# A change to a kernel

A Trainium2 kernel in Tile. Each change is traced through the code before it is run; then its result is given, and at the end why.

## The inputs

From the reference program:

~~~python
kernel_name = 'mk_xattn_ffn_d1_seqx_r2_a8d380'
~~~

The reference program's inputs, by name, type and shape:

~~~text
x: float32 [2, 1024, 2048]
ctx_4096: float32 [2, 2048, 2048]
L0_xattn_x1_scale: float32 [1]
L0_xattn_x1_zp: float32 [1]
L0_xattn_x2_scale: float32 [1]
L0_xattn_x2_zp: float32 [1]
L0_ffn_gate: float32 [8, 16]
L0_ffn_kernel: float32 [2048, 2048]
L0_ffn_bias: float32 [2048]
L0_ffn_lora_A: float32 [16, 32, 2048]
L0_ffn_lora_B: float32 [16, 2048, 32]
L0_ffn_lora_A_shared: float32 [32, 2048]
L0_ffn_lora_B_shared: float32 [2048, 32]
~~~

## The kernel

This version passes the check below.

~~~python
from collections import deque
from contextlib import ExitStack
import concourse.bass as bass
import concourse.tile as tile
from concourse import mybir
from concourse.bass import ds
from concourse.masks import make_identity
from concourse._compat import with_exitstack
F32 = mybir.dt.float32
BF16 = mybir.dt.bfloat16
AF = mybir.ActivationFunctionType
ALU = mybir.AluOpType
AX = mybir.AxisListType
PSUM = bass.MemoryType.PSUM
P = 128
EPS = 1e-5
QMIN, QMAX = 0.0, 255.0
MAGIC = 12582912.0
CENTRE = 128.0
@with_exitstack
def tile_quant_xattn_then_lora_ffn(
    ctx: ExitStack,
    tc: tile.TileContext,
    x: bass.AP,
    ctx_in: bass.AP,
    x1_scale: bass.AP,
    x1_zp: bass.AP,
    x2_scale: bass.AP,
    x2_zp: bass.AP,
    gate: bass.AP,
    w: bass.AP,
    bias: bass.AP,
    lora_a: bass.AP,
    lora_bt: bass.AP,
    a_sh: bass.AP,
    b_sh: bass.AP,
    out: bass.AP,
):
    nc = tc.nc
    B, S, D = x.shape
    KT = D // P
    MT = S // P
    NB = 512
    NN = D // NB
    GB, NL = gate.shape
    R = lora_a.shape[0] // NL
    NC = NL * R // P
    Q = P // R
    GPB = GB // B
    GT = B * S // GB
    MG = GT // P
    H = D // 2
    KH = KT // 2
    RS = 3 * R + 1
    const = ctx.enter_context(tc.tile_pool(name="const", bufs=1))
    work = ctx.enter_context(tc.tile_pool(name="work", bufs=2))
    small = ctx.enter_context(tc.tile_pool(name="small", bufs=4))
    ps_acc = ctx.enter_context(tc.tile_pool(name="ps_acc", bufs=4, space=PSUM))
    ps_t = ctx.enter_context(tc.tile_pool(name="ps_t", bufs=2, space=PSUM))
    ps_m = ctx.enter_context(tc.tile_pool(name="ps_m", bufs=2, space=PSUM))
    y = [const.tile([P, D], F32, tag=f"y{m}", name=f"y{m}") for m in range(MT)]
    zT = [const.tile([P, KT, GT], F32, tag=f"zT{g}", name=f"zT{g}") for g in range(GPB)]
    c1T = [t.bitcast(BF16) for t in zT]
    slot = [const.tile([P, 2, NB], F32, tag=f"slot{i}", name=f"slot{i}") for i in range(8)]
    c2 = [t.rearrange("p k n -> p (k n)").bitcast(BF16).rearrange("p (k n) -> p k n", n=NB) for t in slot]
    stream = [const.tile([P, 2 * NB], F32, tag=f"stream{i}", name=f"stream{i}") for i in range(2)]
    acat = const.tile([P, KT, 5 * R], F32, tag="acat", name="acat")
    bp = const.tile([RS, 2, NB], F32, tag="bp", name="bp")
    axT = const.tile([RS, GPB, GT], F32, tag="axT", name="axT")
    gmat = const.tile([P, NC, GPB, R], F32, tag="gmat", name="gmat")
    st1 = const.tile([P, MT, NN, 6], F32, tag="st1", name="st1")
    st2 = const.tile([P, MT, NN, 6], F32, tag="st2", name="st2")
    r_s = const.tile([P, MT], F32, tag="r_s", name="r_s")
    own_row = [(0, R), (R, 2 * R)]
    sh_row = [2 * R, 0]
    a_col = [0, 2 * R]
    def raw_src(b, n, r):
        return "raw", ctx_in[b, ds(2 * r * P, 2 * P), ds(n * NB, NB)].rearrange("(k p) n -> p k n", p=P)
    def a_src(i):
        return "lora", lora_a[:, ds(i * 2 * P, 2 * P)].rearrange("(c p) i -> p c i", p=P)
    def b_src(n, h):
        return "lora", lora_bt[:, ds(n * NB + h * 2 * P, 2 * P)].rearrange("(c p) i -> p c i", p=P)
    todo = deque()
    for b in range(B):
        for n in range(NN):
            todo.extend(raw_src(b, n, r) for r in range(KT // 2))
            if n > 0:
                todo.extend(a_src(2 * (n - 1) + h) for h in range(2))
        todo.extend(a_src(2 * (NN - 1) + h) for h in range(2))
        for n in range(NN):
            todo.extend(b_src(n, h) for h in range(2))
    loaded = deque()
    n_loads = 0
    def load_next():
        nonlocal n_loads
        if todo:
            kind, src = todo.popleft()
            k = 2 if kind == "raw" else NC
            t = stream[n_loads % 2].rearrange("p (k n) -> p k n", k=k)
            nc.sync.dma_start(out=t, in_=src)
            loaded.append(t)
            n_loads += 1
    def load_x(b, m):
        nc.sync.dma_start(out=y[m], in_=x[b, ds(m * P, P), :])
    def load_w(n, j):
        nc.sync.dma_start(
            out=slot[j],
            in_=w[ds(2 * j * P, 2 * P), ds(n * NB, NB)].rearrange("(k p) n -> p k n", p=P),
        )
    load_x(0, 0)
    load_next()
    load_next()
    sc = const.tile([P, 4], F32, tag="sc", name="sc")
    for i, s in enumerate((x1_scale, x1_zp, x2_scale, x2_zp)):
        nc.scalar.dma_start(out=sc[:, i : i + 1], in_=s.partition_broadcast(P))
    s1, z1, s2, z2 = (sc[:, i : i + 1] for i in range(4))
    inv = const.tile([P, 2], F32, tag="inv", name="inv")
    nc.vector.reciprocal(inv[:, 0:1], s1)
    nc.vector.reciprocal(inv[:, 1:2], s2)
    inv1, inv2 = inv[:, 0:1], inv[:, 1:2]
    k_s = const.tile([P, 6], F32, tag="k_s", name="k_s")
    s12, d1, d2, d1s, d2s, kdd = (k_s[:, i : i + 1] for i in range(6))
    nc.vector.tensor_mul(s12, s1, s2)
    nc.vector.tensor_scalar(d1, z1, -1.0, CENTRE, ALU.mult, ALU.add)
    nc.vector.tensor_scalar(d2, z2, -1.0, CENTRE, ALU.mult, ALU.add)
    nc.vector.tensor_mul(d1s, d1, s12)
    nc.vector.tensor_mul(d2s, d2, s12)
    nc.vector.scalar_tensor_tensor(kdd, d1s, float(D), d2, ALU.mult, ALU.mult)
    ident = const.tile([P, P], F32, tag="ident", name="ident")
    make_identity(nc, ident)
    ident_h = const.tile([P, P], BF16, tag="ident_h", name="ident_h")
    nc.gpsimd.tensor_copy(ident_h, ident)
    ones_h = const.tile([P, P], BF16, tag="ones_h", name="ones_h")
    nc.gpsimd.memset(ones_h, 1.0)
    n_magic = const.tile([P, 1], F32, tag="n_magic", name="n_magic")
    nc.gpsimd.memset(n_magic, -MAGIC)
    n_centre = const.tile([P, 1], F32, tag="n_centre", name="n_centre")
    nc.gpsimd.memset(n_centre, -CENTRE)
    m_ad = const.tile([P, Q], F32, tag="m_ad", name="m_ad")
    nc.vector.tensor_reduce(m_ad, ident.rearrange("p (q r) -> p q r", r=R), AX.X, ALU.add)
    m_rk = const.tile([P, R], F32, tag="m_rk", name="m_rk")
    nc.vector.tensor_reduce(m_rk, ident.rearrange("p (q r) -> p r q", r=R), AX.X, ALU.add)
    gate_b = const.tile([P, GB, NC, Q], F32, tag="gate_b", name="gate_b")
    nc.scalar.dma_start(
        out=gate_b.rearrange("p b c q -> p (b c q)"),
        in_=gate.rearrange("b n -> (b n)").partition_broadcast(P),
    )
    gval = const.tile([P, GB, NC], F32, tag="gval", name="gval")
    nc.vector.tensor_scalar(gval, gate_b[:, :, :, 0], m_ad[:, 0:1], None, ALU.mult)
    for q in range(1, Q):
        nc.vector.scalar_tensor_tensor(gval, gate_b[:, :, :, q], m_ad[:, q : q + 1], gval, ALU.mult, ALU.add)
    nc.scalar.dma_start(out=acat[:, :, 2 * R : 3 * R], in_=a_sh)
    nc.gpsimd.memset(axT[0 : 3 * R], 0.0)
    nc.gpsimd.memset(axT[3 * R : RS], 1.0)
    def norm_stats(stats, name):
        mv = small.tile([P, 2], F32, tag="mv", name=f"mv_{name}")
        nc.vector.bn_aggr(mv, stats.rearrange("p n s -> p (n s)"))
        ve = small.tile([P, 1], F32, tag="ve", name=f"ve_{name}")
        nc.vector.tensor_scalar_add(ve, mv[:, 1:2], EPS)
        sd = small.tile([P, 1], F32, tag="sd", name=f"sd_{name}")
        nc.scalar.activation(sd, ve, AF.Sqrt)
        r0 = small.tile([P, 1], F32, tag="r0", name=f"r0_{name}")
        nc.vector.reciprocal(r0, sd)
        t = small.tile([P, 1], F32, tag="nt", name=f"nt_{name}")
        nc.vector.scalar_tensor_tensor(t, ve, r0, r0, ALU.mult, ALU.mult)
        nc.vector.tensor_scalar(t, t, -0.5, 1.5, ALU.mult, ALU.add)
        rstd = small.tile([P, 1], F32, tag="rstd", name=f"rstd_{name}")
        nc.vector.tensor_mul(rstd, r0, t)
        return mv[:, 0:1], rstd
    def prep_x(b, m):
        nm = f"{b}_{m}"
        g, tok = m // MG, ds((m % MG) * P, P)
        for n in range(NN):
            nc.vector.bn_stats(st1[:, m, n, :], y[m][:, ds(n * NB, NB)])
        mean, rstd = norm_stats(st1[:, m], f"a{nm}")
        rsum = small.tile([P, 2], F32, tag="rsum", name=f"rsum_{nm}")
        for h in range(2):
            t = work.tile([P, H], F32, tag="t", name=f"t_{nm}_{h}")
            nc.vector.tensor_scalar(t, y[m][:, ds(h * H, H)], mean, rstd, ALU.subtract, ALU.mult)
            nc.vector.tensor_scalar(t, t, inv1, z1, ALU.mult, ALU.add)
            nc.vector.tensor_scalar(t, t, QMAX, MAGIC, ALU.min, ALU.add)
            q1 = work.tile([P, H], BF16, tag="q1", name=f"q1_{nm}_{h}")
            nc.scalar.activation(q1, t, AF.Relu, bias=n_magic, accum_out=rsum[:, h : h + 1])
            pt = ps_t.tile([P, KH, P], BF16, tag="pt", name=f"pt_{nm}_{h}")
            for k in range(KH):
                nc.tensor.transpose(pt[:, k, :], q1[:, ds(k * P, P)], ident_h)
            nc.scalar.activation(c1T[g][:, ds(h * KH, KH), tok], pt, AF.Identity, bias=n_centre)
        r_c = small.tile([P, 1], F32, tag="r_c", name=f"r_c_{nm}")
        nc.vector.tensor_scalar(r_c, rsum[:, 0:1], rsum[:, 1:2], -CENTRE * D, ALU.add, ALU.add)
        nc.vector.tensor_mul(r_s[:, m : m + 1], r_c, d2s)
    def quantise(n, r):
        t = loaded.popleft()
        nc.vector.tensor_scalar(t, t, inv2, z2, ALU.mult, ALU.add)
        nc.vector.tensor_scalar(t, t, QMAX, MAGIC, ALU.min, ALU.add)
        nc.vector.tensor_scalar(
            c2[4 * (n % 2) + r // 2][:, ds(2 * (r % 2), 2), :],
            t,
            MAGIC + QMIN,
            MAGIC + CENTRE,
            ALU.max,
            ALU.subtract,
        )
        load_next()
    def column_term(b, n):
        pc = ps_m.tile([P, NB], F32, tag="pm", name=f"pc_{b}_{n}")
        for k in range(KT):
            nc.tensor.matmul(
                pc, ones_h, c2[4 * (n % 2) + k // 4][:, k % 4, :], start=(k == 0), stop=(k == KT - 1)
            )
        col = work.tile([P, NB], F32, tag="col", name=f"col_{b}_{n}", bufs=1)
        nc.vector.tensor_scalar(col, pc, d1s, kdd, ALU.mult, ALU.add)
        return col
    def xattn_tile(b, n, m, col):
        g, cols = m // MG, ds(n * NB, NB)
        tok = ds((m % MG) * P, P)
        pa = ps_acc.tile([P, NB], F32, tag="acc", name=f"pa_{b}_{n}_{m}")
        for k in range(KT):
            nc.tensor.matmul(
                pa,
                c1T[g][:, k, tok],
                c2[4 * (n % 2) + k // 4][:, k % 4, :],
                start=(k == 0),
                stop=(k == KT - 1),
            )
        yb = y[m][:, cols]
        nc.vector.scalar_tensor_tensor(yb, col, r_s[:, m : m + 1], yb, ALU.add, ALU.add)
        nc.vector.scalar_tensor_tensor(yb, pa, s12, yb, ALU.mult, ALU.add)
        nc.vector.bn_stats(st2[:, m, n, :], yb)
    def lora_a_step(b, i):
        t = loaded.popleft()
        pa = ps_m.tile([P, 2, GPB * R], F32, tag="pm", name=f"pla_{b}_{i}")
        for j in range(2):
            for c in range(NC):
                nc.tensor.matmul(
                    pa[:, j, :],
                    t[:, c, ds(j * P, P)],
                    gmat[:, c].rearrange("p b r -> p (b r)"),
                    start=(c == 0),
                    stop=(c == NC - 1),
                )
        for pr in range(2):
            nc.scalar.copy(
                acat[:, ds(2 * i, 2), ds(3 * pr * R, 2 * R)], pa[:, :, ds(2 * pr * R, 2 * R)]
            )
        load_next()
    def lora_b_step(b, n):
        pb = ps_m.tile([P, NB], F32, tag="pm", name=f"plb_{b}_{n}")
        for h in range(2):
            t = loaded.popleft()
            for c in range(NC):
                nc.tensor.matmul(
                    pb[:, ds(h * 2 * P, 2 * P)],
                    gmat[:, c].rearrange("p b r -> p (b r)"),
                    t[:, c, :],
                    start=(c == 0),
                    stop=(c == NC - 1),
                )
            load_next()
        cols = ds(n * NB, NB)
        for g in range(GPB):
            pr, row = g // 2, own_row[g // 2][g % 2]
            nc.scalar.copy(bp[row : row + R, pr, :], pb[g * R : (g + 1) * R, :])
        for pr in range(2):
            nc.sync.dma_start(out=bp[sh_row[pr] : sh_row[pr] + R, pr, :], in_=b_sh[:, cols])
            nc.sync.dma_start(out=bp[3 * R : RS, pr, :], in_=bias[cols].unsqueeze(0))
    def prep_z(b, m):
        nm = f"{b}_{m}"
        g, tok = m // MG, ds((m % MG) * P, P)
        mean, rstd = norm_stats(st2[:, m], f"z{nm}")
        for h in range(2):
            t = work.tile([P, H], F32, tag="t", name=f"z_{nm}_{h}")
            nc.vector.tensor_scalar(t, y[m][:, ds(h * H, H)], mean, rstd, ALU.subtract, ALU.mult)
            for u in range(2):
                pt = ps_t.tile([P, 4, P], F32, tag="pt", name=f"ptz_{nm}_{h}_{u}")
                for k in range(4):
                    nc.tensor.transpose(pt[:, k, :], t[:, ds((4 * u + k) * P, P)], ident)
                nc.scalar.copy(zT[g][:, ds(h * KH + 4 * u, 4), tok], pt)
    def lora_ax(b, g):
        pr = g // 2
        px = ps_m.tile([3 * R, GT], F32, tag="pm", name=f"px_{b}_{g}")
        for k in range(KT):
            nc.tensor.matmul(
                px, acat[:, k, ds(a_col[pr], 3 * R)], zT[g][:, k, :], start=(k == 0), stop=(k == KT - 1)
            )
        for row in (own_row[pr][g % 2], sh_row[pr]):
            nc.scalar.copy(axT[row : row + R, g, :], px[row : row + R, :])
    def ffn_tile(b, n, m):
        g, cols = m // MG, ds(n * NB, NB)
        tok = ds((m % MG) * P, P)
        pf = ps_acc.tile([P, NB], F32, tag="acc", name=f"pf_{b}_{n}_{m}")
        for k in range(KT):
            nc.tensor.matmul(pf, zT[g][:, k, tok], slot[k // 2][:, k % 2, :], start=(k == 0), stop=False)
        nc.tensor.matmul(pf, axT[:, g, tok], bp[:, g // 2, :], start=False, stop=True)
        yb = y[m][:, cols]
        nc.vector.tensor_add(yb, pf, yb)
        nc.gpsimd.dma_start(out=out[b, ds(m * P, P), cols], in_=yb)
    NR = KT // 2
    for b in range(B):
        for c in range(NC):
            for g in range(GPB):
                nc.gpsimd.tensor_scalar_mul(gmat[:, c, g, :], m_rk, gval[:, b * GPB + g, c : c + 1])
        if b == 0:
            prep_x(0, 0)
        for r in range(NR):
            quantise(0, r)
            if b == 0 and r + 1 < MT:
                load_x(0, r + 1)
        for n in range(NN):
            if n > 0:
                for h in range(2):
                    lora_a_step(b, 2 * (n - 1) + h)
            col = column_term(b, n)
            for m in range(MT):
                if n == 0 and b == 0 and m > 0:
                    prep_x(0, m)
                xattn_tile(b, n, m, col)
                if n + 1 < NN:
                    quantise(n + 1, m)
                elif m > 2:
                    prep_z(b, m - 3)
                if n == NN - 1 and m == 0:
                    for j in range(4):
                        load_w(0, j)
        for j in range(4, 8):
            load_w(0, j)
        for h in range(2):
            lora_a_step(b, 2 * (NN - 1) + h)
        for n in range(NN):
            lora_b_step(b, n)
            for m in range(MT):
                if n == 0:
                    if m < 3:
                        prep_z(b, MT - 3 + m)
                    if m % MG == 0:
                        lora_ax(b, m // MG)
                ffn_tile(b, n, m)
                if n == NN - 1 and b + 1 < B:
                    load_x(b + 1, m)
                    if m > 1:
                        prep_x(b + 1, m - 2)
            if n + 1 < NN:
                for j in range(8):
                    load_w(n + 1, j)
        if b + 1 < B:
            for m in range(MT - 2, MT):
                prep_x(b + 1, m)
_OUTS = [((2, 1024, 2048), "float32")]
def _arrays(inputs):
    import numpy as np
    def a(name):
        return np.asarray(inputs[name])
    la, lb = a("L0_ffn_lora_A"), a("L0_ffn_lora_B")
    n, r, d = la.shape
    return {
        "x": a("x"),
        "ctx": a("ctx_4096"),
        "x1_scale": a("L0_xattn_x1_scale"),
        "x1_zp": a("L0_xattn_x1_zp"),
        "x2_scale": a("L0_xattn_x2_scale"),
        "x2_zp": a("L0_xattn_x2_zp"),
        "gate": a("L0_ffn_gate"),
        "w": a("L0_ffn_kernel"),
        "bias": a("L0_ffn_bias"),
        "lora_a": la.reshape(n * r, d),
        "lora_bt": lb.transpose(0, 2, 1).reshape(n * r, lb.shape[1]),
        "a_sh": a("L0_ffn_lora_A_shared").T.reshape(d // P, P, r).transpose(1, 0, 2),
        "b_sh": a("L0_ffn_lora_B_shared").T,
    }
def kernel(**inputs):
    import numpy as _np
    import concourse.bacc as _bacc
    import concourse.tile as _tile
    from concourse import mybir as _mybir
    from concourse.bass_utils import run_bass_kernel_spmd as _run
    nc = _bacc.Bacc("TRN2", target_bir_lowering=False, num_devices=1)
    arrays, args = {}, []
    for name, a in _arrays(inputs).items():
        a = _np.ascontiguousarray(a)
        arrays[f"in_{name}_dram"] = a
        args.append(nc.dram_tensor(f"in_{name}_dram", a.shape, _mybir.dt.from_np(a.dtype), kind="ExternalInput").ap())
    for i, (shape, dtype) in enumerate(_OUTS):
        dt = _mybir.dt.from_np(_np.dtype(dtype))
        args.append(nc.dram_tensor(f"out_{i}_dram", shape, dt, kind="ExternalOutput").ap())
    with _tile.TileContext(nc) as tc:
        tile_quant_xattn_then_lora_ffn(tc, *args)
    r = _run(nc, [arrays], core_ids=[0])
    got = tuple(r.results[0][f"out_{i}_dram"] for i in range(len(_OUTS)))
    return got[0]
~~~

## The check

Each version is built for the chip and then run in the instruction-level simulator with its race detector on. The run must end, and the outputs must be finite and agree with the reference within bounds. A version can fail by a data race, a semaphore race, a deadlock, NaN or inf, wrong values, a read of memory that it has not written, or a refusal by the build. The simulator fills memory that was never written with NaN and refuses most reads of bytes that still belong to an earlier tile. Tile gives a tile its slot at its first write; tiles of one tag take their slots in the order in which the code first writes them, while other ready work may be reordered; a deadlock over slots is found when the kernel is built.

## Change 1, to the kernel above

~~~diff
--- before.py
+++ after.py
@@ -12,11 +12,37 @@
 ALU = mybir.AluOpType
 AX = mybir.AxisListType
 PSUM = bass.MemoryType.PSUM
+DRAM = bass.MemoryType.DRAM
 P = 128
 EPS = 1e-5
 QMIN, QMAX = 0.0, 255.0
 MAGIC = 12582912.0
 CENTRE = 128.0
+OUTER = [
+    ([(0, 0, 1)], [(0, 1, 1), (1, 1, -1)], [(0, 1, 1), (1, 1, 1)]),
+    ([(0, 0, 1), (0, 1, 1)], [(1, 1, 1)], [(0, 1, 1), (0, 0, -1)]),
+    ([(0, 1, 1), (1, 1, -1)], [(1, 0, 1), (1, 1, 1)], [(0, 0, 1)]),
+    ([(0, 0, 1), (1, 1, 1)], [(0, 0, 1), (1, 1, 1)], [(0, 0, 1), (1, 1, 1)]),
+    ([(1, 1, 1)], [(1, 0, 1), (0, 0, -1)], [(1, 0, 1), (0, 0, 1)]),
+    ([(1, 0, 1), (1, 1, 1)], [(0, 0, 1)], [(1, 0, 1), (1, 1, -1)]),
+    ([(1, 0, 1), (0, 0, -1)], [(0, 0, 1), (0, 1, 1)], [(1, 1, 1)]),
+]
+INNER = [
+    ("a11", "b11", "u", True, (0, 0)),
+    ("a12", "b21", "w", True, (0, 0)),
+    ("s2", "t2", "u", False, (1, 0)),
+    ("s3", "t3", "v", True, (1, 1)),
+    ("s1", "t1", "u", False, (1, 1)),
+    ("a22", "t4", "v", False, (1, 0)),
+    ("s4", "b22", "u", False, (0, 1)),
+]
+class Bufs:
+    def __init__(self, tiles):
+        self.spare = deque(tiles)
+    def take(self):
+        return self.spare.popleft()
+    def give(self, t):
+        self.spare.append(t)
 @with_exitstack
 def tile_quant_xattn_then_lora_ffn(
     ctx: ExitStack,
@@ -51,19 +77,17 @@
     MG = GT // P
     H = D // 2
     KH = KT // 2
+    KQ = KT // 4
     RS = 3 * R + 1
     const = ctx.enter_context(tc.tile_pool(name="const", bufs=1))
-    work = ctx.enter_context(tc.tile_pool(name="work", bufs=2))
     small = ctx.enter_context(tc.tile_pool(name="small", bufs=4))
-    ps_acc = ctx.enter_context(tc.tile_pool(name="ps_acc", bufs=4, space=PSUM))
-    ps_t = ctx.enter_context(tc.tile_pool(name="ps_t", bufs=2, space=PSUM))
+    ps_acc = ctx.enter_context(tc.tile_pool(name="ps_acc", bufs=3, space=PSUM))
     ps_m = ctx.enter_context(tc.tile_pool(name="ps_m", bufs=2, space=PSUM))
-    y = [const.tile([P, D], F32, tag=f"y{m}", name=f"y{m}") for m in range(MT)]
-    zT = [const.tile([P, KT, GT], F32, tag=f"zT{g}", name=f"zT{g}") for g in range(GPB)]
-    c1T = [t.bitcast(BF16) for t in zT]
-    slot = [const.tile([P, 2, NB], F32, tag=f"slot{i}", name=f"slot{i}") for i in range(8)]
-    c2 = [t.rearrange("p k n -> p (k n)").bitcast(BF16).rearrange("p (k n) -> p k n", n=NB) for t in slot]
-    stream = [const.tile([P, 2 * NB], F32, tag=f"stream{i}", name=f"stream{i}") for i in range(2)]
+    dram = ctx.enter_context(tc.tile_pool(name="dram", bufs=1, space=DRAM))
+    y = [const.tile([P, MG, D], F32, tag=f"y{g}", name=f"y{g}") for g in range(GPB)]
+    big = Bufs([const.tile([P, KQ, NB], F32, tag=f"big{i}", name=f"big{i}") for i in range(9)])
+    lit = Bufs([const.tile([P, KQ, GT], F32, tag=f"lit{i}", name=f"lit{i}") for i in range(10)])
+    q1b = [const.tile([P, H], BF16, tag=f"q1b{i}", name=f"q1b{i}") for i in range(2)]
     acat = const.tile([P, KT, 5 * R], F32, tag="acat", name="acat")
     bp = const.tile([RS, 2, NB], F32, tag="bp", name="bp")
     axT = const.tile([RS, GPB, GT], F32, tag="axT", name="axT")
@@ -71,9 +95,18 @@
     st1 = const.tile([P, MT, NN, 6], F32, tag="st1", name="st1")
     st2 = const.tile([P, MT, NN, 6], F32, tag="st2", name="st2")
     r_s = const.tile([P, MT], F32, tag="r_s", name="r_s")
+    colt = const.tile([P, NB], F32, tag="colt", name="colt")
+    zs = [
+        [[dram.tile([P, KQ, GT], F32, tag=f"zs{b}{g}{q}", name=f"zs{b}{g}{q}") for q in range(4)] for g in range(GPB)]
+        for b in range(B)
+    ]
     own_row = [(0, R), (R, 2 * R)]
     sh_row = [2 * R, 0]
     a_col = [0, 2 * R]
+    def bf(t, n):
+        return t.rearrange("p k n -> p (k n)").bitcast(BF16).rearrange("p (k n) -> p k n", n=n)
+    def flat(t):
+        return t.rearrange("p k n -> p (k n)")
     def raw_src(b, n, r):
         return "raw", ctx_in[b, ds(2 * r * P, 2 * P), ds(n * NB, NB)].rearrange("(k p) n -> p k n", p=P)
     def a_src(i):
@@ -90,23 +123,17 @@
         for n in range(NN):
             todo.extend(b_src(n, h) for h in range(2))
     loaded = deque()
-    n_loads = 0
     def load_next():
-        nonlocal n_loads
         if todo:
             kind, src = todo.popleft()
-            k = 2 if kind == "raw" else NC
-            t = stream[n_loads % 2].rearrange("p (k n) -> p k n", k=k)
+            buf = lit.take()
+            t = flat(buf).rearrange("p (k n) -> p k n", k=2 if kind == "raw" else NC)
             nc.sync.dma_start(out=t, in_=src)
-            loaded.append(t)
-            n_loads += 1
+            loaded.append((buf, t))
+    def next_loaded():
+        return loaded.popleft()
     def load_x(b, m):
-        nc.sync.dma_start(out=y[m], in_=x[b, ds(m * P, P), :])
-    def load_w(n, j):
-        nc.sync.dma_start(
-            out=slot[j],
-            in_=w[ds(2 * j * P, 2 * P), ds(n * NB, NB)].rearrange("(k p) n -> p k n", p=P),
-        )
+        nc.sync.dma_start(out=y[m // MG][:, m % MG, :], in_=x[b, ds(m * P, P), :])
     load_x(0, 0)
     load_next()
     load_next()
@@ -167,67 +194,68 @@
         rstd = small.tile([P, 1], F32, tag="rstd", name=f"rstd_{name}")
         nc.vector.tensor_mul(rstd, r0, t)
         return mv[:, 0:1], rstd
-    def prep_x(b, m):
+    def halves(buf):
+        f = flat(buf)
+        return f[:, 0:H], f[:, H : 2 * H]
+    def prep_x(b, m, c1T, wk):
         nm = f"{b}_{m}"
         g, tok = m // MG, ds((m % MG) * P, P)
+        ym = y[g][:, m % MG, :]
         for n in range(NN):
-            nc.vector.bn_stats(st1[:, m, n, :], y[m][:, ds(n * NB, NB)])
+            nc.vector.bn_stats(st1[:, m, n, :], ym[:, ds(n * NB, NB)])
         mean, rstd = norm_stats(st1[:, m], f"a{nm}")
         rsum = small.tile([P, 2], F32, tag="rsum", name=f"rsum_{nm}")
-        for h in range(2):
-            t = work.tile([P, H], F32, tag="t", name=f"t_{nm}_{h}")
-            nc.vector.tensor_scalar(t, y[m][:, ds(h * H, H)], mean, rstd, ALU.subtract, ALU.mult)
+        for h, t in enumerate(halves(wk)):
+            nc.vector.tensor_scalar(t, ym[:, ds(h * H, H)], mean, rstd, ALU.subtract, ALU.mult)
             nc.vector.tensor_scalar(t, t, inv1, z1, ALU.mult, ALU.add)
             nc.vector.tensor_scalar(t, t, QMAX, MAGIC, ALU.min, ALU.add)
-            q1 = work.tile([P, H], BF16, tag="q1", name=f"q1_{nm}_{h}")
+            q1 = q1b[h]
             nc.scalar.activation(q1, t, AF.Relu, bias=n_magic, accum_out=rsum[:, h : h + 1])
-            pt = ps_t.tile([P, KH, P], BF16, tag="pt", name=f"pt_{nm}_{h}")
+            pt = ps_m.tile([P, KH, P], BF16, tag="pm", name=f"pt_{nm}_{h}")
             for k in range(KH):
                 nc.tensor.transpose(pt[:, k, :], q1[:, ds(k * P, P)], ident_h)
             nc.scalar.activation(c1T[g][:, ds(h * KH, KH), tok], pt, AF.Identity, bias=n_centre)
         r_c = small.tile([P, 1], F32, tag="r_c", name=f"r_c_{nm}")
         nc.vector.tensor_scalar(r_c, rsum[:, 0:1], rsum[:, 1:2], -CENTRE * D, ALU.add, ALU.add)
         nc.vector.tensor_mul(r_s[:, m : m + 1], r_c, d2s)
-    def quantise(n, r):
-        t = loaded.popleft()
+    def quantise(c2, r):
+        buf, t = next_loaded()
         nc.vector.tensor_scalar(t, t, inv2, z2, ALU.mult, ALU.add)
         nc.vector.tensor_scalar(t, t, QMAX, MAGIC, ALU.min, ALU.add)
         nc.vector.tensor_scalar(
-            c2[4 * (n % 2) + r // 2][:, ds(2 * (r % 2), 2), :],
-            t,
-            MAGIC + QMIN,
-            MAGIC + CENTRE,
-            ALU.max,
-            ALU.subtract,
+            c2[r // 4][:, ds(2 * (r % 4), 2), :], t, MAGIC + QMIN, MAGIC + CENTRE, ALU.max, ALU.subtract
         )
+        lit.give(buf)
         load_next()
-    def column_term(b, n):
+    def take_c2():
+        bufs = [big.take() for _ in range(2)]
+        return bufs, [bf(t, NB) for t in bufs]
+    def column_term(b, n, c2):
         pc = ps_m.tile([P, NB], F32, tag="pm", name=f"pc_{b}_{n}")
         for k in range(KT):
-            nc.tensor.matmul(
-                pc, ones_h, c2[4 * (n % 2) + k // 4][:, k % 4, :], start=(k == 0), stop=(k == KT - 1)
-            )
-        col = work.tile([P, NB], F32, tag="col", name=f"col_{b}_{n}", bufs=1)
-        nc.vector.tensor_scalar(col, pc, d1s, kdd, ALU.mult, ALU.add)
-        return col
-    def xattn_tile(b, n, m, col):
-        g, cols = m // MG, ds(n * NB, NB)
-        tok = ds((m % MG) * P, P)
-        pa = ps_acc.tile([P, NB], F32, tag="acc", name=f"pa_{b}_{n}_{m}")
-        for k in range(KT):
-            nc.tensor.matmul(
-                pa,
-                c1T[g][:, k, tok],
-                c2[4 * (n % 2) + k // 4][:, k % 4, :],
-                start=(k == 0),
-                stop=(k == KT - 1),
-            )
-        yb = y[m][:, cols]
-        nc.vector.scalar_tensor_tensor(yb, col, r_s[:, m : m + 1], yb, ALU.add, ALU.add)
-        nc.vector.scalar_tensor_tensor(yb, pa, s12, yb, ALU.mult, ALU.add)
-        nc.vector.bn_stats(st2[:, m, n, :], yb)
+            nc.tensor.matmul(pc, ones_h, c2[k // 8][:, k % 8, :], start=(k == 0), stop=(k == KT - 1))
+        nc.vector.tensor_scalar(colt, pc, d1s, kdd, ALU.mult, ALU.add)
+    def xattn_pair(b, n, g, c1T, c2):
+        cols = ds(n * NB, NB)
+        pa = ps_acc.tile([P, MG, NB], F32, tag="acc", name=f"pa_{b}_{n}_{g}")
+        for j in range(MG):
+            for k in range(KT):
+                nc.tensor.matmul(
+                    pa[:, j, :],
+                    c1T[g][:, k, ds(j * P, P)],
+                    c2[k // 8][:, k % 8, :],
+                    start=(k == 0),
+                    stop=(k == KT - 1),
+                )
+            m = g * MG + j
+            yb = y[g][:, j, cols]
+            nc.vector.scalar_tensor_tensor(yb, colt, r_s[:, m : m + 1], yb, ALU.add, ALU.add)
+        yp = y[g][:, :, cols]
+        nc.vector.scalar_tensor_tensor(yp, pa, s12, yp, ALU.mult, ALU.add)
+        for j in range(MG):
+            nc.vector.bn_stats(st2[:, g * MG + j, n, :], y[g][:, j, cols])
     def lora_a_step(b, i):
-        t = loaded.popleft()
+        buf, t = next_loaded()
         pa = ps_m.tile([P, 2, GPB * R], F32, tag="pm", name=f"pla_{b}_{i}")
         for j in range(2):
             for c in range(NC):
@@ -239,14 +267,13 @@
                     stop=(c == NC - 1),
                 )
         for pr in range(2):
-            nc.scalar.copy(
-                acat[:, ds(2 * i, 2), ds(3 * pr * R, 2 * R)], pa[:, :, ds(2 * pr * R, 2 * R)]
-            )
+            nc.scalar.copy(acat[:, ds(2 * i, 2), ds(3 * pr * R, 2 * R)], pa[:, :, ds(2 * pr * R, 2 * R)])
+        lit.give(buf)
         load_next()
     def lora_b_step(b, n):
         pb = ps_m.tile([P, NB], F32, tag="pm", name=f"plb_{b}_{n}")
         for h in range(2):
-            t = loaded.popleft()
+            buf, t = next_loaded()
             for c in range(NC):
                 nc.tensor.matmul(
                     pb[:, ds(h * 2 * P, 2 * P)],
@@ -255,6 +282,7 @@
                     start=(c == 0),
                     stop=(c == NC - 1),
                 )
+            lit.give(buf)
             load_next()
         cols = ds(n * NB, NB)
         for g in range(GPB):
@@ -263,87 +291,237 @@
         for pr in range(2):
             nc.sync.dma_start(out=bp[sh_row[pr] : sh_row[pr] + R, pr, :], in_=b_sh[:, cols])
             nc.sync.dma_start(out=bp[3 * R : RS, pr, :], in_=bias[cols].unsqueeze(0))
-    def prep_z(b, m):
+    def prep_z(b, m, zq, wk):
         nm = f"{b}_{m}"
         g, tok = m // MG, ds((m % MG) * P, P)
         mean, rstd = norm_stats(st2[:, m], f"z{nm}")
-        for h in range(2):
-            t = work.tile([P, H], F32, tag="t", name=f"z_{nm}_{h}")
-            nc.vector.tensor_scalar(t, y[m][:, ds(h * H, H)], mean, rstd, ALU.subtract, ALU.mult)
+        for h, t in enumerate(halves(wk)):
+            nc.vector.tensor_scalar(t, y[g][:, m % MG, ds(h * H, H)], mean, rstd, ALU.subtract, ALU.mult)
             for u in range(2):
-                pt = ps_t.tile([P, 4, P], F32, tag="pt", name=f"ptz_{nm}_{h}_{u}")
-                for k in range(4):
+                pt = ps_m.tile([P, KQ, P], F32, tag="pm", name=f"ptz_{nm}_{h}_{u}")
+                for k in range(KQ):
                     nc.tensor.transpose(pt[:, k, :], t[:, ds((4 * u + k) * P, P)], ident)
-                nc.scalar.copy(zT[g][:, ds(h * KH + 4 * u, 4), tok], pt)
-    def lora_ax(b, g):
+                nc.scalar.copy(zq[2 * h + u][:, :, tok], pt)
+    def lora_ax(b, g, zq):
         pr = g // 2
         px = ps_m.tile([3 * R, GT], F32, tag="pm", name=f"px_{b}_{g}")
         for k in range(KT):
             nc.tensor.matmul(
-                px, acat[:, k, ds(a_col[pr], 3 * R)], zT[g][:, k, :], start=(k == 0), stop=(k == KT - 1)
+                px,
+                acat[:, k, ds(a_col[pr], 3 * R)],
+                zq[k // KQ][:, k % KQ, :],
+                start=(k == 0),
+                stop=(k == KT - 1),
             )
         for row in (own_row[pr][g % 2], sh_row[pr]):
             nc.scalar.copy(axT[row : row + R, g, :], px[row : row + R, :])
-    def ffn_tile(b, n, m):
-        g, cols = m // MG, ds(n * NB, NB)
-        tok = ds((m % MG) * P, P)
-        pf = ps_acc.tile([P, NB], F32, tag="acc", name=f"pf_{b}_{n}_{m}")
-        for k in range(KT):
-            nc.tensor.matmul(pf, zT[g][:, k, tok], slot[k // 2][:, k % 2, :], start=(k == 0), stop=False)
-        nc.tensor.matmul(pf, axT[:, g, tok], bp[:, g // 2, :], start=False, stop=True)
-        yb = y[m][:, cols]
-        nc.vector.tensor_add(yb, pf, yb)
-        nc.gpsimd.dma_start(out=out[b, ds(m * P, P), cols], in_=yb)
+    def group_z(b, g, wk):
+        zq = [lit.take() for _ in range(4)]
+        for j in range(MG):
+            prep_z(b, g * MG + j, zq, wk)
+        for q in range(4):
+            nc.scalar.dma_start(out=zs[b][g][q], in_=zq[q])
+        lora_ax(b, g, zq)
+        for q in range(4):
+            lit.give(zq[q])
+    def lora_pair(b, n, g):
+        cols = ds(n * NB, NB)
+        pl = ps_acc.tile([P, MG, NB], F32, tag="acc", name=f"pl_{b}_{n}_{g}")
+        for j in range(MG):
+            nc.tensor.matmul(pl[:, j, :], axT[:, g, ds(j * P, P)], bp[:, g // 2, :], start=True, stop=True)
+        yp = y[g][:, :, cols]
+        nc.vector.tensor_add(yp, pl, yp)
+    NO = len(OUTER)
+    last_use = {}
+    for o, (_, _, dests) in enumerate(OUTER):
+        for I, J, _ in dests:
+            last_use[I, J] = o
+    class Operands:
+        def __init__(self, b, o):
+            self.b, self.o = b, o
+            self.t = {}
+            self.wait = {}
+        def load(self, name):
+            i, j = int(name[1]) - 1, int(name[2]) - 1
+            a_terms, b_terms, _ = OUTER[self.o]
+            got = []
+            if name[0] == "a":
+                for I, K, _ in a_terms:
+                    t = lit.take()
+                    nc.sync.dma_start(out=t, in_=zs[self.b][2 * I + i][2 * K + j])
+                    got.append(t)
+            else:
+                for K, J, _ in b_terms:
+                    t = big.take()
+                    k0, n0 = (2 * K + i) * KQ * P, (2 * J + j) * NB
+                    nc.sync.dma_start(out=t, in_=w[ds(k0, KQ * P), ds(n0, NB)].rearrange("(k p) n -> p k n", p=P))
+                    got.append(t)
+            self.wait[name] = got
+        def block(self, name):
+            got = self.wait.pop(name)
+            a_terms, b_terms, _ = OUTER[self.o]
+            terms, eng, pool = (a_terms, nc.gpsimd, lit) if name[0] == "a" else (b_terms, nc.vector, big)
+            if len(got) == 2:
+                eng.tensor_tensor(got[0], got[0], got[1], ALU.add if terms[1][2] > 0 else ALU.subtract)
+                pool.give(got[1])
+            self.t[name] = got[0]
+        def comb(self, name, p, q, op, place=None):
+            eng, pool = (nc.gpsimd, lit) if p[0] in "as" else (nc.vector, big)
+            out_t = self.t.pop(place) if place else pool.take()
+            at = {**self.t, place: out_t}
+            eng.tensor_tensor(out_t, at[p], at[q], op)
+            self.t[name] = out_t
+        def drop(self, name):
+            (lit if name[0] in "as" else big).give(self.t.pop(name))
+    AHEAD = {
+        1: lambda p: (p.load("b11"), p.load("a11")),
+        2: lambda p: (p.block("b11"), p.block("a11"), p.load("b12"), p.load("a21")),
+        3: lambda p: (p.block("b12"), p.block("a21"), p.load("a22")),
+        4: lambda p: (p.comb("t1", "b12", "b11", ALU.subtract), p.block("a22"), p.load("b22")),
+        5: lambda p: (p.block("b22"), p.comb("s1", "a21", "a22", ALU.add), p.load("b21"), p.load("a12")),
+        6: lambda p: (
+            p.comb("t2", "b22", "t1", ALU.subtract),
+            p.comb("s2", "s1", "a11", ALU.subtract),
+            p.block("b21"),
+            p.block("a12"),
+        ),
+    }
+    OWN = {
+        0: lambda p: (
+            p.comb("t3", "b22", "b12", ALU.subtract, place="b12"),
+            p.comb("s3", "a11", "a21", ALU.subtract, place="a21"),
+        ),
+        2: lambda p: (
+            p.comb("t4", "b21", "t2", ALU.subtract, place="b21"),
+            p.comb("s4", "a12", "s2", ALU.subtract, place="a12"),
+        ),
+    }
+    DROP = {0: ("a11", "b11"), 2: ("t2", "s2"), 3: ("t3", "s3"), 4: ("t1", "s1"), 5: ("t4", "a22"), 6: ("s4", "b22")}
+    def product(b, o, s, ops, chains):
+        an, bn, chain, opens, (i, j) = INNER[s]
+        if opens:
+            chains[chain] = ps_acc.tile([P, MG, NB], F32, tag="acc", name=f"f{chain}_{b}_{o}")
+        ps = chains[chain]
+        ends = not any(c == chain and not op for _, _, c, op, _ in INNER[s + 1 :])
+        at, bt = ops.t[an], ops.t[bn]
+        for m in range(MG):
+            for k in range(KQ):
+                nc.tensor.matmul(
+                    ps[:, m, :],
+                    at[:, k, ds(m * P, P)],
+                    bt[:, k, :],
+                    start=(opens and k == 0),
+                    stop=(ends and k == KQ - 1),
+                    skip_group_check=True,
+                )
+    def spread(b, o, s, chains):
+        _, _, chain, _, (i, j) = INNER[s]
+        final = s == max(k for k, e in enumerate(INNER) if e[4] == (i, j))
+        for I, J, sign in OUTER[o][2]:
+            g, cols = 2 * I + i, ds((2 * J + j) * NB, NB)
+            yp = y[g][:, :, cols]
+            nc.vector.tensor_tensor(yp, yp, chains[chain], ALU.add if sign > 0 else ALU.subtract)
+            if final and last_use[I, J] == o:
+                nc.scalar.dma_start(out=out[b, ds(g * GT, GT), cols].rearrange("(j p) n -> p j n", p=P), in_=yp)
+    def first_operands(b):
+        p = Operands(b, 0)
+        for s in sorted(AHEAD):
+            yield lambda s=s: AHEAD[s](p)
+        yield p
+    def ffn(b, ops, meanwhile):
+        for o in range(NO):
+            nxt = Operands(b, o + 1) if o + 1 < NO else None
+            chains = {}
+            for s in range(len(INNER)):
+                product(b, o, s, ops, chains)
+                if s in OWN:
+                    OWN[s](ops)
+                if nxt and s in AHEAD:
+                    AHEAD[s](nxt)
+                spread(b, o, s, chains)
+                for name in DROP.get(s, ()):
+                    ops.drop(name)
+                meanwhile(o, s)
+            ops = nxt
     NR = KT // 2
+    c1T_bufs = [big.take() for _ in range(GPB)]
+    c1T = [bf(t, GT) for t in c1T_bufs]
+    wk = big.take()
+    c2_bufs = c2 = None
     for b in range(B):
         for c in range(NC):
             for g in range(GPB):
                 nc.gpsimd.tensor_scalar_mul(gmat[:, c, g, :], m_rk, gval[:, b * GPB + g, c : c + 1])
         if b == 0:
-            prep_x(0, 0)
-        for r in range(NR):
-            quantise(0, r)
-            if b == 0 and r + 1 < MT:
-                load_x(0, r + 1)
+            prep_x(0, 0, c1T, wk)
+            c2_bufs, c2 = take_c2()
+            for r in range(NR):
+                quantise(c2, r)
+                if r + 1 < MT:
+                    load_x(0, r + 1)
         for n in range(NN):
             if n > 0:
                 for h in range(2):
                     lora_a_step(b, 2 * (n - 1) + h)
-            col = column_term(b, n)
-            for m in range(MT):
-                if n == 0 and b == 0 and m > 0:
-                    prep_x(0, m)
-                xattn_tile(b, n, m, col)
+            column_term(b, n, c2)
+            if n + 1 < NN:
+                nxt_bufs, nxt = take_c2()
+            for g in range(GPB):
+                if n == 0:
+                    for m in range(g * MG, (g + 1) * MG):
+                        if (b == 0 and m > 0) or (b > 0 and m >= 4):
+                            prep_x(b, m, c1T, wk)
+                xattn_pair(b, n, g, c1T, c2)
                 if n + 1 < NN:
-                    quantise(n + 1, m)
-                elif m > 2:
-                    prep_z(b, m - 3)
-                if n == NN - 1 and m == 0:
-                    for j in range(4):
-                        load_w(0, j)
-        for j in range(4, 8):
-            load_w(0, j)
+                    for r in range(2 * g, 2 * g + 2):
+                        quantise(nxt, r)
+                else:
+                    big.give(c1T_bufs[g])
+                    if g > 0:
+                        group_z(b, g - 1, wk)
+            for t in c2_bufs:
+                big.give(t)
+            if n + 1 < NN:
+                c2_bufs, c2 = nxt_bufs, nxt
         for h in range(2):
             lora_a_step(b, 2 * (NN - 1) + h)
+        first = Operands(b, 0)
+        group_z(b, GPB - 1, wk)
+        big.give(wk)
         for n in range(NN):
             lora_b_step(b, n)
-            for m in range(MT):
-                if n == 0:
-                    if m < 3:
-                        prep_z(b, MT - 3 + m)
-                    if m % MG == 0:
-                        lora_ax(b, m // MG)
-                ffn_tile(b, n, m)
-                if n == NN - 1 and b + 1 < B:
+            for g in range(GPB):
+                lora_pair(b, n, g)
+            for s in {0: (1, 2), 1: (3,), 2: (4, 5), 3: (6,)}[n]:
+                AHEAD[s](first)
+        state = {}
+        def meanwhile(o, s):
+            if b + 1 == B or o < NO - 2:
+                return
+            if o == NO - 2:
+                if s < 4:
+                    load_x(b + 1, s)
+                return
+            if s == 0:
+                state["c1b"] = [big.take() for _ in range(2)]
+                state["wk"] = big.take()
+                state["c1T"] = [bf(t, GT) for t in state["c1b"]]
+            if s < 4:
+                prep_x(b + 1, s, state["c1T"], state["wk"])
+            if s == 3:
+                state["c2"] = take_c2()
+            if s >= 3:
+                for r in range(2 * (s - 3), 2 * (s - 3) + 2):
+                    quantise(state["c2"][1], r)
+            if s == len(INNER) - 1:
+                state["c1b"] += [big.take() for _ in range(2)]
+                state["c1T"] += [bf(t, GT) for t in state["c1b"][2:]]
+                for m in range(4, MT):
                     load_x(b + 1, m)
-                    if m > 1:
-                        prep_x(b + 1, m - 2)
-            if n + 1 < NN:
-                for j in range(8):
-                    load_w(n + 1, j)
+        ffn(b, first, meanwhile)
         if b + 1 < B:
-            for m in range(MT - 2, MT):
-                prep_x(b + 1, m)
+            c1T_bufs, c1T, wk = state["c1b"], state["c1T"], state["wk"]
+            c2_bufs, c2 = state["c2"]
 _OUTS = [((2, 1024, 2048), "float32")]
 def _arrays(inputs):
     import numpy as np
~~~

### Trace

1. The diff, in order.
- `OUTER` (Strassen) and `INNER` (Winograd) tables; `Bufs`, a Python free list over persistent tiles.
- Pools: `work` and `ps_t` removed; `ps_acc` bufs 3; `y` per group; 9 `big`, 10 `lit`, `q1b`, `colt`, DRAM `zs`.
- `load_next` takes from `lit`; `load_w` removed.
- `prep_x`, `quantise`, `column_term`: new buffers, transposes under tag `pm`.
- `xattn_pair`, `lora_pair`: two-bank tiles under tag `acc`.
- `group_z` writes `zs`; `Operands`, `product`, `spread`, `ffn` replace `ffn_tile`.
- Main loop, with `meanwhile` prefetching batch b+1.

2. Shapes. B=2, MT=8, KT=16, NN=4, KQ=4, H=1024. `for pr in range(2)` over `GPB * R` columns gives GPB=4, GT=256, MG=2. `memset(axT[3 * R : RS])` and `pb` of 128 partitions give R=32. `big` is 8 KiB, `lit` 4 KiB, matching the old `stream` of 1024 floats. `bf(t, GT)` is [16, 256], `bf(t, NB)` is [8, 512]; `c2[r // 4]` with `2 * (r % 4)` puts k-tile 2r at `c2[k // 8][:, k % 8]`. The indices agree.

3. SBUF bytes per partition. New: `y` 65536, `big` 73728, `lit` 40960, `q1b` 4096, `colt` 2048, sum 186368. Removed: `y` 65536, `zT` 65536, `slot` 32768, `stream` 8192, `work` 8192+4096+2048, sum 186368. The total is unchanged.

4. PSUM. `acc` is 2×512 fp32, two banks, times 3 is 6; `pm` is one bank (bf16 [8,128] is 2 KiB, fp32 [4,128] is 2 KiB), times 2. Total 8 banks. Each matmul writes `[:, m, :]`, one bank. The Trainium skill, "Advanced Engine Details and Errata", says trn2 may read several banks in one instruction. Each VectorE op has one PSUM input; GpSimd touches only `lit`.

5. Slots of `acc`. Per o: `u` at s=0, `w` at 1, `v` at 3. `w` is last read at s=1, `v` at 5, `u` at 6. Three live at most; the next `u` and `w` take the slots of `w` and `v`, the next `v` waits on `spread` at s=6, which depends only on earlier work. No cycle forms.

6. Chain reopening. `u` gets `start=True` only at s=0, k=0, per bank; `ends` is true for `u` only at s=6, for `v` at s=5. The Trainium skill, "PSUM — Partial Sum Buffer", allows a synchronised read in the middle of a group; `start` clears only its own bank, and no other live tile shares it. Tile orders each read against the next matmul into the same tile.

7. Inner algebra. S1=A21+A22, S2=S1−A11, S3=A11−A21, S4=A12−S2, T1=B12−B11, T2=B22−T1, T3=B22−B12, coded t4=B21−T2=−T4. With P1=A11B11, P2=A12B21, P3=S4B22, P4=A22T4, P5=S1T1, P6=S2T2, P7=S3T3: C11 gets P1 (s0)+P2 (s1). C21 gets P1+P6 (s2) and P7−P4 (s5). C22 gets P7 (s3) and P1+P6+P5 (s4). C12 gets P1+P6+P5+P3 (s6). All four are Winograd's formulas.

8. Outer algebra. o0: A11(B12−B22) to C12+, C22+. o1: (A11+A12)B22 to C12+, C11−. o2: (A12−A22)(B21+B22) to C11+. o3: (A11+A22)(B11+B22) to C11, C22. o4: A22(B21−B11) to C21, C11. o5: (A21+A22)B11 to C21+, C22−. o6: (A21−A11)(B11+B12) to C22+. This is Strassen; first terms are all positive, as `block` assumes. `last_use`: (0,1)→1, (0,0)→4, (1,0)→5, (1,1)→6. `final` falls at s=1, 5, 4, 6, the last spread of each inner block, so all sixteen output blocks are stored once, after their last add.

9. In-place `comb`. `place="b12"` pops `b12`, and `at` maps it back, so the op reads the old value. OWN[0] needs `a11` and runs before DROP[0]; OWN[2] needs `t2`, `s2` and runs before DROP[2]. `product` at s=1 reads `a12`, `b21` before OWN[2] overwrites them. DROP covers a11, a21 (s3), a22, a12 (s4), s1, s2, and the six b tiles.

10. `big` count in attention. `c1T` 4, `wk` 1, `c2` 2, `nxt` 2: 9 exactly. At n=3 everything but `wk` returns; `wk` returns after `group_z(b, 3)`. `c1T_bufs[g]` is given after its last reader.

11. `big` count in `ffn`. ops enters with b11, b12, t1, b22, t2, b21: 6. After s0: 5. s1: load b11, up to 2: 7. s2: block 6, load b12 8, drop t2 7. s3: block 6, drop 5. s4: t1 6, load b22 8, drop 7. s5: block 6, load b21 8, drop 7. s6: t2 8, block 7, drop 6. Peak 8 of 9. At o=6: after s0 5, plus 3 is 8; s2 drop 7; s3 drop 6, plus `take_c2` 8; s4 7, s5 6, s6 5, plus 2 is 7, the entry state of batch 1.

12. `lit` count. The stream holds 2 in batch 0, leaving 8. ops enters with 6; s0 5; s1 7; s2 6, 8, drop 7; s3 6, 8, drop 7; s4 block 6, drop 5; s5 s1 6, load a12 8, drop 7; s6 s2 8, block 7, drop 6. Peak 8 of 8, so `popleft` never meets an empty deque. `first` with one A term peaks at 6; `group_z` takes 4.

13. Stream order. `todo` runs raw n0, raw n1, a0-1, raw n2, a2-3, raw n3, a4-5, a6-7, b. Consumption matches: `nxt` quantised during n, `lora_a_step` at the start of n+1. Batch 1's raw n0 is used at o=6, s=3..6, r=0..7.

14. `acat` against `lora_ax`. `group_z(b, g - 1, wk)` at n=3, g=1..3 calls `lora_ax(b, g, zq)`, which reads `acat[:, k, ds(a_col[pr], 3 * R)]` for k=0..15. `lora_a_step(b, i)` writes k-tiles 2i, 2i+1, columns 0:64 and 96:160. By n=3 only i=0..5 have run, k=0..11. Steps i=6, 7 come after the n loop: `lora_a_step(b, 2 * (NN - 1) + h)`. The old code called `lora_ax` after them; the new code calls it before for groups 0, 1, 2.

15. Consequence. For b=0, g=0, pr=0: columns 0:96 at k=12. Columns 64:96 come from the `a_sh` DMA; columns 0:64 at k=12..15 have no earlier writer. Tile orders by program history, so the later copy waits on this read. The stationary operand holds never-written bytes, which the simulator fills with NaN; `acat` is a persistent tile in a one-slot tag, so no earlier tile owns them. `px` rows 0:64 become NaN, `axT[0:32, 0]` copies them, `lora_pair` sums over those rows, and `y[0]` becomes NaN for all tokens of the group. Groups 1 and 2 follow likewise. In batch 1 the read finds batch 0's values, finite but wrong.

16. The early `load_x(b + 1, s)` at o=5. Tiles 0..3 are `y[0]`, `y[1]`, I=0, whose last uses are o=1 and o=4. Tiles 4..7 load at o=6, s=6, after the last spread. Tile's write-after-read tracking holds these loads behind the stores. `zs` is a pool tile; its writes precede its loads in program order.

17. Weighing. Space, slots, free lists and algebra close. The read of `acat` k=12..15 in step 15 happens on every schedule in batch 0, before any `ffn` work. It should surface as NaN in `px`, `axT` and the output; a refusal of the unwritten read is the second possibility, less likely since the bytes belong to no earlier tile. The stale values of batch 1 come later. The forecast is NaN.

Verdict before the run: it produces NaN or inf (chance of passing: 2 in 100).

### Result

The version read memory that it had not written, or went out of bounds.

~~~text
RuntimeError: Attempt to read data for sbuf tensor acat_94 (id: 31) accessed memory that's partially uninitialized
~~~

## Trying a fix

Steps 14 and 15 name this fault: `acat` in the message, likely k-tiles 12 to 15, is read by the early `lora_ax` before `lora_a_step` 6 and 7. Their loads follow 4 and 5 directly in `todo`, so both steps can run before the attention of n=3.

~~~diff
--- before.py
+++ after.py
@@ -464,4 +464,7 @@
                 for h in range(2):
                     lora_a_step(b, 2 * (n - 1) + h)
+            if n == NN - 1:
+                for h in range(2):
+                    lora_a_step(b, 2 * n + h)
             column_term(b, n, c2)
             if n + 1 < NN:
@@ -484,6 +487,4 @@
             if n + 1 < NN:
                 c2_bufs, c2 = nxt_bufs, nxt
-        for h in range(2):
-            lora_a_step(b, 2 * (NN - 1) + h)
         first = Operands(b, 0)
         group_z(b, GPB - 1, wk)
~~~

All eight `lora_a_step` calls now precede every `lora_ax` of the batch, which also removes the stale read in batch 1. No quantise runs at n=3, so stream order holds; each step returns one `lit` buffer before taking another, and no tile is added. A fault hidden so far in the `zs` round trip or in the mid-chain reads of `u` and `v` remains possible, but their counts and algebra close. Chance of passing: 86 in 100.

The patched version passed the check.

The patched version passed the check; it was not run on a chip. The patch cures the fault and keeps the early `group_z`. It gives up a little freedom: the `pm` tiles of steps 6 and 7 now come before that of `column_term` at n=3. Placing both steps just before the first `group_z` would also do. The passing run found no fault in the `zs` round trip or the mid-chain reads. The numbers in the try recount correctly.

## Why change 1 failed

The order comes from the code, and the rule that decides the case comes from the message: the simulator stops at a matmul's read of SBUF operand bytes never written, in a persistent tile as well. In the original kernel the second n loop held every `lora_ax`, after all the steps that fill its operand.

By the code a chip would be harmed too (not run): groups 0 to 2 would multiply leftover SBUF bytes in batch 0 and batch 0's gated values in batch 1.

The trace in hindsight. The forecast of failure and its cause were right; the form was not. Step 14 decided it. Step 15 is false in "`px` rows 0:64 become NaN": the run stopped with an error on the read, so the NaN that the step goes on to derive in `axT` and `y[0]` did not arise either. Step 17 is false in "It should surface as NaN" and in calling the refusal "less likely since the bytes belong to no earlier tile": never-written bytes of a persistent tile were refused as well, which settles that doubt. R=32 in step 2 was inferred. Step 4's "GpSimd touches only `lit`" holds only for the new `Operands` code: GpSimd also writes `gmat`, `axT` and constants, all in SBUF, so its conclusion about PSUM stands. The totals of steps 3, 11 and 12 recount correctly (186368 bytes, peaks of 8).

To carry over. When a change moves a consumer such as `lora_ax` earlier into a loop, list the slices it reads and check that every step filling that persistent tile piecewise has been issued before the new call site, the steps after the loop included. In this simulator a matmul operand with never-written SBUF bytes ended in a refused read, not in NaN.
